# A change to a kernel

A Trainium2 kernel in raw Bass. Each change is traced through the code before it is run; then its result is given, and at the end why.

## The inputs

From the reference program:

~~~python
kernel_name = 'mk_adj_resnorm_d1_adj_r2_7b90ea'
_drawn_inputs = setup_inputs
def setup_inputs(seed: int=0):
    np.random.seed(seed)
    _w = jnp.asarray
    def _rec_inputs():
        import jax
        import jax.numpy as jnp
        _gk = jax.random.key(seed)
        x = -0.000929 + 1 * jax.random.normal(jax.random.fold_in(_gk, 1), (1354, 256), jnp.float32)
        _w = (1.0 + jnp.arange(1354, dtype=jnp.float32)) ** (-0.5)
        _w = _w / _w.mean()
        _pij = jnp.clip(0.0118168 * _w[:, None] * _w[None, :], 0.0, 1.0)
        _a = jax.random.uniform(jax.random.fold_in(_gk, 2), (1354, 1354)) < _pij
        _af = _a.astype(jnp.float32)
        _af = _af * jax.random.uniform(jax.random.fold_in(_gk, 3), (1354, 1354), jnp.float32, 0.05, 5.22011)
        adj = _af
        return (x, adj)
    x, adj = _rec_inputs()
    def _L0_gnn_setup():
        import jax, jax.numpy as jnp
        import numpy as np
        N = 1024
        HID = 256
        H = 8
        key = jax.random.key(seed)
        ks = jax.random.split(key, 8)
        x = jax.random.normal(ks[0], (N, HID), dtype=jnp.float32)
        sp = jax.random.normal(ks[1], (N, N), dtype=jnp.float32)
        zero_mask = jax.random.uniform(ks[2], (N, N)) < 0.2
        spatial_encoding = jnp.where(zero_mask, 0.0, sp)
        edge_encoding = jax.random.normal(ks[3], (N, N), dtype=jnp.float32)
        s = 1.0 / np.sqrt(HID)
        Wq = jax.random.normal(ks[4], (HID, HID * H), dtype=jnp.float32) * s
        Wk = jax.random.normal(ks[5], (HID, HID * H), dtype=jnp.float32) * s
        Wv = jax.random.normal(ks[6], (HID, HID * H), dtype=jnp.float32) * s
        Wout = jax.random.normal(ks[7], (HID * H, HID), dtype=jnp.float32) * (1.0 / np.sqrt(HID * H))
        return {'x': x, 'spatial_encoding': spatial_encoding, 'edge_encoding': edge_encoding, 'Wq': Wq, 'Wk': Wk, 'Wv': Wv, 'Wout': Wout}
    _L0_gnn_all = _L0_gnn_setup()
    _L0_gnn_in = {k: v for k, v in _L0_gnn_all.items() if k in ('Wq', 'Wk', 'Wv', 'Wout')}
    del _L0_gnn_all
    return {'x': x, 'adj': adj, 'L0_gnn_Wq': _L0_gnn_in['Wq'], 'L0_gnn_Wk': _L0_gnn_in['Wk'], 'L0_gnn_Wv': _L0_gnn_in['Wv'], 'L0_gnn_Wout': _L0_gnn_in['Wout']}
def setup_inputs(seed=0):
    import zlib
    import numpy as np
    out = dict(_drawn_inputs(seed))
    spreads = {}
    factors = {}
    for name, (base, spread) in spreads.items():
        noise = np.random.default_rng([zlib.crc32(name.encode()), seed]).standard_normal(out[name].shape)
        drawn = base * np.exp(spread * noise) if base else spread * noise
        out[name] = jnp.asarray(drawn.astype(out[name].dtype))
    for name, factor in factors.items():
        out[name] = (out[name] * factor).astype(out[name].dtype)
    return out
~~~

## The kernel

This version passes the check below. Parts that the changes do not touch are left out, as marked.

~~~python
import concourse.bass as bass
from concourse import mybir
from contextlib import ExitStack
FP32 = mybir.dt.float32
F32R = mybir.dt.float32r
BF16 = mybir.dt.bfloat16
ACT = mybir.ActivationFunctionType
ALU = mybir.AluOpType
N = 1354
D = 256
H = 8
P = 128
C = H
DC = D // P
TILES = -(-N // P)
NP = TILES * P
LAST = N - (TILES - 1) * P
PARTS = 3
STEP = (N - 1) // PARTS
WIN = STEP + 1
FLAT = N * C
BANK = 512
CG = 4
SQ = 32
BLOCKS = -(-N // SQ)
NB = BLOCKS * SQ
QK_SETS = 2 * DC * C // CG
USES = QK_SETS // 2
# ... lines 29 to 32 left out
V_BUFS = 5
TERMS = ((0, 0), (0, 1), (1, 0))
SPANS = ((0, 512), (512, 1024), (1024, N))
HALVES = ((0, 5), (5, TILES))
MASKED = 1e30
# ... lines 38 to 46 stand in the diff
WIDE = tuple(SQ * t for t in TOGETHER)
COLS = tuple(min(4 * w, N - f) for w, f in zip(WIDE, FIRST))
MOST = max(COLS)
SHUFFLE = 8 * 16
SHUFFLE_LAST = 8 * 16
def place(t):
    j = min(t // 2, GROUPS - 1)
    return j, t - 2 * j
# ... lines 55 to 59 left out
def begun(i):
    return attended(i)[0]
def program(nc, x, adj, wq, wk, wv, wout, y):
# ... lines 63 to 66 left out
    class Region:
        at = base
        def __init__(self, size):
            size = -(-size // 32) * 32
            self.start, self.end = Region.at, Region.at + size
            Region.at = self.end
            self.next = self.start
        def put(self, name, shape, dt):
            size = 2 if dt == BF16 else 4
            for s in shape[1:]:
                size *= s
            size = -(-size // 32) * 32
            assert self.next + size <= self.end, name
            t = nc.alloc_sbuf_tensor_at(name, shape, dt, offset=self.next)
            self.next += size
            return t
        def again(self, skip=0):
            self.next = self.start + skip
            return self
    keep = Region(13312)
    acct = keep.put("acct", [P, DC, N], FP32)
# ... lines 88 to 104 left out
    v_out = [keep.put(f"v_out{b}", [P, BANK], FP32) for b in range(V_BUFS)]
    assert keep.next <= keep.start + 4 * DC * N
    r = Region(LANDS * C * D * 4)
    land = [r.put(f"land{b}", [P, C * D], FP32) for b in range(LANDS)]
    r.again()
    edge = [r.put(f"edge{b}", [P, N], FP32) for b in range(EDGES)]
    kraw = r.put("kraw", [P, DC, N], FP32)
    mark = r.next - r.start
# ... lines 113 to 119 stand in the diff
    k2 = [r.put(f"k_{s}", [P, DC, N], F32R) for s in ("hi", "lo")]
    turned = [r.put(f"turned{b}", [P, BLOCKS * WIDE[-1]], FP32) for b in range(2)]
    prob = [r.put(f"prob{b}", [P, NB], FP32) for b in range(2)]
    r = Region(2 * TILES * MOST * 4 + 32 + 2 * TILES * D * 4 + 2 * DC * MOST * 4 + 64)
    xt2 = [r.put(f"xt_{s}", [P, DC, N], F32R) for s in ("hi", "lo")]
    wv2 = [r.put(f"wv_{s}", [P, DC, C * D], F32R) for s in ("hi", "lo")]
    r.again()
    pt_hi_t = r.put("pt_hi", [P, TILES, MOST], F32R)
    pt_lo_1 = r.put("pt_lo1", [P, TILES, MOST], F32R)
    v2 = [r.put(f"v_{s}", [P, TILES, D], F32R) for s in ("hi", "lo")]
    o2 = [r.put(f"o_{s}", [P, DC, MOST], F32R) for s in ("hi", "lo")]
# ... lines 131 to 134 left out
    r.again()
    qraw = r.put("qraw", [P, DC, NP], FP32)
    vraw = r.put("vraw", [P, TILES, D], FP32)
    pt_lo_0 = r.put("pt_lo0", [P, TILES, MOST], F32R)
    wo2 = [r.put(f"wo_{s}", [P, DC, D], F32R) for s in ("hi", "lo")]
    wo_raw = r.put("wo_raw", [P, DC, D], FP32)
# ... lines 141 to 147 stand in the diff
        sets = [ps[:, 4 * s * BANK:4 * (s + 1) * BANK].rearrange("p (c n) -> p c n", c=4) for s in range(2)]
        score = ps[:, 0:N]
        o_ps = ps[:, 4 * BANK:6 * BANK].rearrange("p (c n) -> p c n", c=DC)
        y_ps = ps[:, 6 * BANK:8 * BANK].rearrange("p (c n) -> p c n", c=DC)
# ... lines 152 to 167 stand in the diff
        xt_hi, xt_ready = sem("xt_hi"), sem("xt_ready")
        w_loaded = [sem(f"w_loaded{b}") for b in range(LANDS)]
        w_hi, w_ready = sem("w_hi"), sem("w_ready")
        set_full = [sem(f"set_full{s}") for s in range(2)]
        set_free = [sem(f"set_free{s}") for s in range(2)]
        spilled = [sem(f"spilled{i}") for i in range(BUFS)]
        v_full, v_free = sem("v_full"), sem("v_free")
        v_spilled = [sem(f"v_spilled{i}") for i in range(V_BUFS)]
# ... lines 176 to 180 left out
        prob_clear, pt_clear = sem("prob_clear"), sem("pt_clear")
        k_loaded, q_loaded, v_loaded, wo_loaded = sem("k_loaded"), sem("q_loaded"), sem("v_loaded"), sem("wo_loaded")
        k_hi, k_lo, q_hi, q_ready = sem("k_hi"), sem("k_lo"), sem("q_hi"), sem("q_ready")
        v_hi, v_lo, wo_hi, wo_ready = sem("v_hi"), sem("v_lo"), sem("wo_hi"), sem("wo_ready")
# ... lines 185 to 187 left out
        end_turned, end_hi, end_lo = sem("end_turned"), sem("end_hi"), sem("end_lo")
        moved = [sem(f"moved{b}") for b in range(2)]
        moved_last = [sem(f"moved_last{b}") for b in range(2)]
        pt_hi, pt_lo, av_done = sem("pt_hi"), sem("pt_lo"), sem("av_done")
        o_hi, o_lo, y_done, y_added = sem("o_hi"), sem("o_lo"), sem("y_done"), sem("y_added")
        x_again, rows_turned, z_made = sem("x_again"), sem("rows_turned"), sem("z_made")
# ... lines 194 to 202 left out
        def pieces():
            half = C * D // 2
            cut = [(0, k, g * half, (g + 1) * half) for g in range(2) for k in range(DC)]
            cut += [(m, k, 0, C * D) for m in (1, 2) for k in range(DC)]
            for n, piece in enumerate(cut):
                yield *piece, n % LANDS, n // LANDS
# ... lines 209 to 216 stand in the diff
        EDGE_ORDER = [(n + EDGES) % TILES for n in range(TILES)]
        def edge_rows(t):
            j, s = place(t)
            for a in range(4):
                n0 = FIRST[j] + WIDE[j] * a + SQ * s
                if n0 < N:
# ... lines 223 to 230 left out
            return b, E_IN[b] + 16 * (i // EDGES)
        HEAD_SPILLS = 2 * DC
        def head_spilled(engine):
            for b in range(BUFS):
                engine.wait_ge(spilled[b], 16 * len(range(b, HEAD_SPILLS, BUFS)))
        def by_blocks(g):
            return WIDE[g % GROUPS] - (SQ if g == GROUPS * H - 1 else 0)
        def end_piece(n):
            k0, k1, bank = ENDS[n]
# ... lines 240 to 246 stand in the diff
                engine.wait_ge(spilled[b], 16 * len(range(b, SPILLS, BUFS)))
        block = ctx.enter_context(nc.Block())
        @block.sync
        def _(sp):
# ... lines 251 to 274 left out
            for part in range(PARTS):
                for m, dc, cg, s, u in groups():
# ... lines 277 to 280 left out
                    for s in range(2):
                        sp.wait_ge(set_free[s], part * USES + u + 1)
# ... lines 283 to 290 left out
                        head_spilled(sp)
                        sp.dma_start(kraw[:, :, :], kscr[:, :, 0:N]).then_inc(k_loaded, 16)
# ... lines 293 to 305 stand in the diff
                             ).then_inc(v_loaded, 16)
                sp.dma_start(vraw[0:LAST, TILES - 1, :], vscr[h * N + (TILES - 1) * P:(h + 1) * N, :]
                             ).then_inc(v_loaded, 16)
            def load_wout(h):
                sp.dma_start(wo_raw[:, :, :], wout[h * D:(h + 1) * D, :].rearrange("(c p) n -> p c n", p=P)
                             ).then_inc(wo_loaded, 16)
# ... lines 312 to 320 stand in the diff
                    for q in range(4):
                        nb = len(range(q, BLOCKS, 4))
                        sp.dma_start(dst[SQ * q:SQ * q + SQ, 0:nb, a * WIDE[j]:a * WIDE[j] + w],
                                     src[SQ * a:SQ * a + SQ, q:BLOCKS:4, 0:w]).then_inc(moved[g % 2], 16)
            for b in range(EDGES):
                sp.wait_ge(e_stored[b], 16 * len(range(b, TILES, EDGES)))
            for i in range(H * TILES):
                h, t = i // TILES, i % TILES
                j, s = place(t)
# ... lines 330 to 341 left out
                if t == 7 and h < H - 1:
                    sp.wait_ge(q_ready, TILES * (h + 1))
                    sp.dma_start(qraw[:, :, 0:N], qscr[:, :, (h + 1) * N:(h + 2) * N]).then_inc(q_loaded, 16)
                if i == END - 1 or s == TOGETHER[j] - 1 and i < END:
# ... lines 346 to 352 stand in the diff
                        sp.wait_ge(v_lo, 2 * (h + 1))
                        if h == 0:
                            values_spilled(sp, V_PIECES)
# ... lines 356 to 359 left out
                elif t == 6:
                    sp.wait_ge(v_lo, 2 * H)
# ... lines 362 to 364 left out
            for t in range(TILES):
                rows = min(P, N - t * P)
# ... lines 367 to 370 left out
        def _(pool):
# ... lines 372 to 414 left out
            def split_v(h, half):
                k0, k1 = HALVES[half]
                pool.wait_ge(v_hi, 2 * h + half + 1)
                nc.gpsimd.tensor_tensor(v2[1][:, k0:k1, :], vraw[:, k0:k1, :], v2[0][:, k0:k1, :].bitcast(FP32),
                                        ALU.subtract).then_inc(v_lo, 1)
            def split_wo(h):
                pool.wait_ge(wo_loaded, 16 * (h + 1))
                if h > 0:
                    pool.wait_ge(y_done, GROUPS * h)
                for c in range(DC):
                    nc.gpsimd.tensor_tensor(wo2[0][:, c, :], wo_raw[:, c, :],
                                            zeros[:, :, :].rearrange("p c n -> p (c n)"), ALU.add).then_inc(wo_hi, 1)
                pool.wait_ge(wo_hi, DC * (h + 1))
                nc.gpsimd.tensor_tensor(wo2[1][:, :, :], wo_raw[:, :, :], wo2[0][:, :, :].bitcast(FP32),
                                        ALU.subtract).then_inc(wo_ready, 1)
            split_q(0)
            split_q(1)
            pool.wait_ge(q_ready, 2)
            spilled_all(pool)
            nc.gpsimd.memset(pt_lo_t[0][3 * SQ:P, TILES - 1, :].bitcast(FP32), 0.0).then_inc(pt_clear, 1)
            pool.wait_ge(pt_clear, 1)
# ... lines 436 to 445 stand in the diff
                    for q in range(4):
                        nb = len(range(q, BLOCKS, 4))
                        pool.dma_start(dst[SQ * q:SQ * q + SQ, 0:nb, a * WIDE[j]:a * WIDE[j] + w],
# ... lines 449 to 465 stand in the diff
                    shuffle_last(GROUPS * h + t // 2 - 1)
            shuffle_last(GROUPS * H - 1)
        @block.scalar
        def _(act):
            def split_x(i):
                n0, n1 = xt_nodes[i]
                act.wait_ge(x_turned, i + 1)
                nc.scalar.activation(xt2[0][:, :, n0:n1], xtp[i], ACT.Copy).then_inc(xt_hi, 1)
            split_x(0)
            for n, (m, k, c0, c1, b, use) in enumerate(pieces()):
# ... lines 476 to 480 left out
                nc.scalar.activation(w2[m][0][:, k, c0:c1], land[b][:, c0:c1], ACT.Copy).then_inc(w_hi, 1)
# ... lines 482 to 491 left out
            def split_k(h, c):
                n0, n1 = SPANS[c]
# ... lines 494 to 496 left out
                nc.scalar.activation(k2[0][:, :, n0:n1], kraw[:, :, n0:n1], ACT.Copy).then_inc(k_hi, 1)
            def evacuate(n):
                rows, bank = min(P, N - n // CG * P), n if n < 4 else 4 + n % 4
                act.wait_ge(v_full, n + 1)
                if n >= V_BUFS:
                    act.wait_ge(v_spilled[n % V_BUFS], 16 * (n // V_BUFS))
                nc.scalar.activation(v_out[n % V_BUFS][0:rows, :], ps[0:rows, bank * BANK:(bank + 1) * BANK], ACT.Copy
                                     ).then_inc(v_free, 1)
            for s in range(2):
# ... lines 506 to 513 stand in the diff
                act.wait_ge(biased, i + 1)
                nc.scalar.activation(prob[b][:, 0:N], prob[b][:, 0:N], ACT.Exp, bias=nmin[:, b:b + 1],
# ... lines 516 to 518 left out
            def normalise(i):
                b = i % 2
                act.wait_ge(rden_ready, i + 1)
                nc.scalar.activation(prob[b][:, 0:N], prob[b][:, 0:N], ACT.Copy, scale=rden[:, b:b + 1]
                                     ).then_inc(normed, 1)
            def high(g, half):
                k0, k1 = HALVES[half]
                c = COLS[g % GROUPS]
                act.wait_ge(moved[g % 2], SHUFFLE * (g // 2 + 1))
# ... lines 528 to 534 stand in the diff
                act.wait_ge(av_done, 2 * g + 2)
                if g > 0:
                    act.wait_ge(y_done, g)
                nc.scalar.activation(o2[0][:, :, 0:c], o_ps[:, :, 0:c], ACT.Copy).then_inc(o_hi, 1)
            def values_high(h, half):
                k0, k1 = HALVES[half]
                act.wait_ge(v_loaded, 32 * (h + 1))
                if h > 0:
                    act.wait_ge(av_done, 2 * (GROUPS * h - 1) + half + 1)
                else:
                    act.wait_ge(v_full, V_PIECES)
# ... lines 546 to 574 stand in the diff
                    evacuate(n)
            def end_high(n):
                got, hi, _ = end_piece(n)
                act.wait_ge(end_turned, min(n, 1) + 1)
                act.wait_ge(pt_lo, 2 * (GROUPS * H - 1) + min(n, 1) + 1)
                nc.scalar.activation(hi, got, ACT.Copy).then_inc(end_hi, 1)
            def deviation(t0, t1):
                act.wait_ge(mean_done, t1)
                nc.scalar.activation(std[:, t0:t1], mv[:, t0:t1, 1], ACT.Sqrt, bias=eps[:, :]).then_inc(std_done, 1)
# ... lines 584 to 597 stand in the diff
                n0, n1 = xt_nodes[i]
                dve.wait_ge(xt_hi, i + 1)
                nc.vector.tensor_tensor(xt2[1][:, :, n0:n1], xtp[i], xt2[0][:, :, n0:n1].bitcast(FP32), ALU.subtract
                                        ).then_inc(xt_ready, 1)
            split_x(0)
            for n, (m, k, c0, c1, b, use) in enumerate(pieces()):
# ... lines 604 to 609 left out
                nc.vector.tensor_tensor(w2[m][1][:, k, c0:c1], land[b][:, c0:c1],
                                        w2[m][0][:, k, c0:c1].bitcast(FP32), ALU.subtract).then_inc(w_ready, 1)
# ... lines 612 to 653 left out
            def turn_blocks(i):
                h, t = i // TILES, i % TILES
                j, s = place(t)
                g = GROUPS * h + j
                dst = turned[g % 2][:, 0:BLOCKS * WIDE[j]].rearrange("p (b w) -> p b w", w=WIDE[j])
                dve.wait_ge(normed, i + 1)
                if g >= 2:
                    dve.wait_ge(moved[g % 2], SHUFFLE * (g // 2))
                    dve.wait_ge(moved_last[g % 2], SHUFFLE_LAST * (g // 2))
                nc.vector.transpose(dst[:, :, SQ * s:SQ * s + SQ],
                                    prob[i % 2][:, :].rearrange("p (b w) -> p b w", w=SQ)).then_inc(blocked, 1)
            def low(g, half):
# ... lines 666 to 674 stand in the diff
                nc.vector.tensor_tensor(o2[1][:, :, 0:c], o_ps[:, :, 0:c], o2[0][:, :, 0:c].bitcast(FP32),
                                        ALU.subtract).then_inc(o_lo, 1)
            def add(g):
                j = g % GROUPS
                n0, c = FIRST[j], COLS[j]
                dve.wait_ge(y_done, g + 1)
                to = acct[:, :, n0:n0 + c]
                if g == 0:
                    values_spilled(dve, V_PIECES)
                if g < GROUPS:
                    nc.vector.tensor_copy(to, y_ps[:, :, 0:c]).then_inc(y_added, 1)
                else:
                    dve.wait_ge(y_added, g)
                    nc.vector.tensor_tensor(to, y_ps[:, :, 0:c], to, ALU.add).then_inc(y_added, 1)
            for c in range(3):
                split_k(0, c)
            for i in range(H * TILES):
                h, t = i // TILES, i % TILES
                bias(i)
# ... lines 694 to 714 stand in the diff
                if i == END - 1:
                    turn_blocks(i)
            def end_low(n):
                got, hi, lo = end_piece(n)
# ... lines 719 to 748 stand in the diff
            def finish(n, t0, t1):
                dve.wait_ge(std_done, n + 1)
                nc.vector.reciprocal(rstd[:, t0:t1], std[:, t0:t1]).then_inc(rstd_done, 1)
                dve.wait_ge(rstd_done, n + 1)
                for t in range(t0, t1):
                    rows = min(P, N - t * P)
# ... lines 755 to 784 stand in the diff
            for i, tiles in enumerate((range(EARLY_X), range(EARLY_X, TILES))):
                if i == 0:
# ... lines 787 to 789 left out
                for k in range(DC):
                    for t in tiles:
                        rows, at = min(P, N - t * P), (t - tiles[0]) * P
                        last = nc.tensor.transpose(xtp[i][:, k, at:at + rows], xraw[0:rows, t, k * P:(k + 1) * P],
                                                   ident[0:rows, 0:rows])
                last.then_inc(x_turned, 1)
            for part in range(PARTS):
                for m, dc, cg, s, u in groups():
                    if (m, dc) == (0, 0):
                        pe.wait_ge(xt_ready, cg + 1)
                    if part * USES + u > 0:
                        pe.wait_ge(set_free[s], part * USES + u)
                    for k in range(DC):
                        if part == 0 and (m, dc) == (0, 0):
                            pe.wait_ge(w_ready, cg * DC + k + 1)
                        elif part == 0 and (dc, cg) == (0, 0):
                            pe.wait_ge(w_ready, K_PIECES + (m - 1) * DC + k + 1)
                        for c in range(CG):
                            col = (CG * cg + c) * D + dc * P
                            for n, (a, b) in enumerate(TERMS):
                                last = nc.tensor.matmul(sets[s][:, c, 0:WIN], w2[m][a][:, k, col:col + P],
# ... lines 811 to 831 stand in the diff
                if i == 0:
                    pe.wait_ge(v_free, CG)
                else:
                    pe.wait_ge(biased, i)
                for c, (n0, n1) in enumerate(SPANS):
                    if t == 0:
                        pe.wait_ge(k_lo, 3 * h + c + 1)
                    for n, (dc, (a, b)) in enumerate((dc, ab) for dc in range(DC) for ab in TERMS):
                        last = nc.tensor.matmul(score[:, n0:n1], q2[i % 2][a][:, dc, :], k2[b][:, dc, n0:n1],
                                                start=n == 0, stop=n == 5)
                last.then_inc(scored, 1)
            def attend(g, k0, k1):
                h, c = g // GROUPS, COLS[g % GROUPS]
                if k0 == 0:
                    if g == 0:
                        pe.wait_ge(v_free, V_PIECES)
                    else:
                        pe.wait_ge(o_lo, g)
                for k in range(k0, k1):
                    for half in range(2):
                        if k == max(k0, HALVES[half][0]) and k < HALVES[half][1]:
                            pe.wait_ge(v_lo, 2 * h + half + 1)
                            pe.wait_ge(pt_lo, 2 * g + half + 1)
# ... lines 855 to 861 stand in the diff
                                                    start=k == 0 and n == 0, stop=k == TILES - 1 and n == 2)
                    if k + 1 in (HALVES[0][1], TILES):
                        last.then_inc(av_done, 1)
            def project(g):
                h, c = g // GROUPS, COLS[g % GROUPS]
                pe.wait_ge(o_lo, g + 1)
                pe.wait_ge(wo_ready, h + 1)
                if g > 0:
                    pe.wait_ge(y_added, g)
                for e in range(DC):
                    for n, (d, (a, b)) in enumerate((d, ab) for d in range(DC) for ab in TERMS):
                        last = nc.tensor.matmul(y_ps[:, e, 0:c], wo2[a][:, d, e * P:(e + 1) * P], o2[b][:, d, 0:c],
# ... lines 874 to 886 stand in the diff
                                                   acct[:, e, t * P:t * P + rows], ident[:, :])
                last.then_inc(rows_turned, 1)
            for i in range(H * TILES):
# ... lines 890 to 897 stand in the diff
                    attend(g, k0, k1)
            def turn_end():
                pe.wait_ge(normed, END + 1)
                for n, (k0, k1, bank) in enumerate(ENDS):
                    for k in range(k0, k1):
                        rows, at = min(P, N - k * P), bank * BANK + (k - k0) * END_ROWS
                        last = nc.tensor.transpose(ps[0:rows, at:at + END_ROWS],
                                                   prob[END % 2][0:END_ROWS, k * P:k * P + rows],
# ... lines 906 to 938 stand in the diff
    from concourse.bass_utils import run_bass_kernel_spmd as run
# ... lines 940 to 949 left out
~~~

## The check

Each version is built for the chip and then run in the instruction-level simulator with its race detector on. The run must end, and the outputs must be finite and agree with the reference within bounds. A version can fail by a data race, a semaphore race, a deadlock, NaN or inf, wrong values, a read of memory that it has not written, or a refusal by the build. The simulator fills memory that was never written with NaN and refuses most reads of bytes that still belong to an earlier tile.

## Change 1, to the kernel above

~~~diff
--- before.py
+++ after.py
@@ -38,9 +38,10 @@
 FLOOR = 1e6
 NOFLOOR = 3e38
 EPS = 1e-5
-V_FIRST = 0
-V_BEHIND = ((1, 2, 3, 4), (5, 6, 7, 8), (9,), (10,))
 V_PIECES = CG * TILES
+V_AHEAD = 2 * CG
+V_BEHIND = (range(8, 20), range(20, 36), range(36, 40), range(40, 42), range(42, V_PIECES))
+V_SOON = len(V_BEHIND) - 1
 GROUPS = 5
 FIRST = tuple(2 * P * j for j in range(GROUPS))
 TOGETHER = (2, 2, 2, 2, 3)
@@ -113,7 +114,7 @@
     q2 = [[r.put(f"q_{s}{b}", [P, DC, P], F32R) for s in ("hi", "lo")] for b in range(2)]
     r.again(mark)
     absent = r.put("absent", [P, N], BF16)
-    r = Region(2 * 10848 + 2 * BLOCKS * WIDE[-1] * 4 + 2 * NB * 4)
+    r = r2 = Region(2 * 10848 + 2 * BLOCKS * WIDE[-1] * 4 + 2 * NB * 4)
     wk2 = [r.put(f"wk_{s}", [P, DC, C * D], F32R) for s in ("hi", "lo")]
     wq2 = [r.put(f"wq_{s}", [P, DC, C * D], F32R) for s in ("hi", "lo")]
     r.again()
@@ -141,7 +142,11 @@
     r.again()
     z = r.put("z", [P, TILES, D], FP32)
     xrow = r.put("xrow", [P, TILES, D], FP32)
+    r2.again(2 * 10848)
+    pt_lo_2 = r2.put("pt_lo2", [P, TILES, MOST], F32R)
     pt_lo_t = [pt_lo_0, pt_lo_1]
+    def pt_lo_of(g):
+        return pt_lo_2 if g == GROUPS * H - 1 else pt_lo_t[g % 2]
     w2 = (wk2, wq2, wv2)
     with ExitStack() as ctx:
         ps = ctx.enter_context(nc.psum_tensor("ps", [P, 8 * BANK], FP32))
@@ -152,16 +157,13 @@
         xtp = [ps[:, 0:2 * BANK].rearrange("p (k n) -> p k n", k=DC)[:, :, 0:EARLY_X * P],
                ps[:, 4 * BANK:8 * BANK].rearrange("p (k n) -> p k n", k=DC)[:, :, 0:N - EARLY_X * P]]
         xt_nodes = ((0, EARLY_X * P), (EARLY_X * P, N))
-        PAIRS = ((0, 1), (2, 3), (4, 5), (6, 7), (8,), (9,), (10,))
-        PAIR_BANK = (3, 3, 0, 1, 2, 3, 0)
+        LOTS = ((0, 1), (8, 9), (10,), (2, 3), (4, 5), (6, 7))
+        LOT_BANK = (3, 3, 3, 0, 3, 0)
         END = H * TILES - 1
         END_ROWS = 3 * SQ
         ENDS = ((0, 5, 0), (5, 10, 1), (10, 11, 2))
-        ROW_BLOCKS = ((0, P), (P, 2 * P), (2 * P, COLS[-1]))
-        BLOCK_BANK = (6, 7, 1)
-        def block_y(b):
-            n0, n1 = ROW_BLOCKS[b]
-            return ps[:, BLOCK_BANK[b] * BANK:BLOCK_BANK[b] * BANK + DC * (n1 - n0)].rearrange("p (c n) -> p c n", c=DC)
+        LAST_TILES = (8, 9, 10)
+        LAST_BANK = (6, 7, 2)
         def sem(name):
             return ctx.enter_context(nc.semaphore(name))
         x_early, x_loaded, ident_made, x_turned = sem("x_early"), sem("x_loaded"), sem("ident_made"), sem("x_turned")
@@ -209,8 +211,6 @@
         K_PIECES = 2 * DC
         PIECES = K_PIECES + 2 * DC
         SPILLS = PARTS * 2 * DC
-        def v_pieces(t):
-            return range(CG * t, CG * t + CG)
         def values_spilled(engine, pieces):
             for b in range(V_BUFS):
                 engine.wait_ge(v_spilled[b], 16 * len(range(b, pieces, V_BUFS)))
@@ -240,7 +240,7 @@
             rows = min(P, N - k0 * P)
             got = ps[0:rows, bank * BANK:bank * BANK + (k1 - k0) * END_ROWS].rearrange("p (k a i) -> p k a i", a=3, i=SQ)
             hi, lo = (p[0:rows, k0:k1, 0:3 * WIDE[-1]].rearrange("p k (a w) -> p k a w", a=3)[:, :, :, 2 * SQ:3 * SQ]
-                      for p in (pt_hi_t, pt_lo_t[(GROUPS * H - 1) % 2]))
+                      for p in (pt_hi_t, pt_lo_2))
             return got, hi, lo
         def spilled_all(engine):
             for b in range(BUFS):
@@ -293,13 +293,14 @@
                     if n == SPILLS - 3:
                         sp.wait_ge(spilled[0], 16 * len(range(0, SPILLS, BUFS)))
                         sp.dma_start(qraw[:, :, 0:N], qscr[:, :, 0:N]).then_inc(q_loaded, 16)
-            def store_values(t):
+            def store_values(n):
+                t, c = n // CG, n % CG
                 rows = min(P, N - t * P)
                 to = vscr[t * P * C:(t * P + rows) * C, :].rearrange("(p c e) d -> p c (e d)", c=CG, e=C // CG)
-                for c, n in enumerate(v_pieces(t)):
-                    sp.wait_ge(v_free, n + 1)
-                    sp.dma_start(to[:, c, :], v_out[n % V_BUFS][0:rows, :]).then_inc(v_spilled[n % V_BUFS], 16)
-            store_values(V_FIRST)
+                sp.wait_ge(v_free, n + 1)
+                sp.dma_start(to[:, c, :], v_out[n % V_BUFS][0:rows, :]).then_inc(v_spilled[n % V_BUFS], 16)
+            for n in range(V_AHEAD):
+                store_values(n)
             def load_values(h):
                 sp.dma_start(vraw[:, 0:TILES - 1, :],
                              vscr[h * N:h * N + (TILES - 1) * P, :].rearrange("(k p) d -> p k d", p=P)
@@ -312,9 +313,12 @@
             def shuffle(g):
                 j = g % GROUPS
                 src = turned[g % 2][:, 0:BLOCKS * WIDE[j]].rearrange("p (b w) -> p b w", w=WIDE[j])
-                dst = pt_lo_t[g % 2][:, :, :].bitcast(FP32)
+                dst = pt_lo_of(g)[:, :, :].bitcast(FP32)
                 sp.wait_ge(pt_clear, min(g, 1) + 1)
-                if g >= 2:
+                if g == GROUPS * H - 1:
+                    sp.wait_ge(moved[0], SHUFFLE * (g // 2 + 1))
+                    sp.wait_ge(moved_last[0], SHUFFLE_LAST * (g // 2 + 1))
+                elif g >= 2:
                     sp.wait_ge(av_done, 2 * (g - 2) + 2)
                 for a in range(2):
                     w = min(by_blocks(g), COLS[j] - a * WIDE[j])
@@ -346,7 +350,7 @@
                     sp.wait_ge(blocked, i + 1)
                     shuffle(GROUPS * h + j)
                 if h < H - 1:
-                    if t == 1:
+                    if t == (5 if h == 0 else 1):
                         sp.wait_ge(k_lo, 3 * (h + 1))
                         sp.dma_start(kraw[:, :, :], kscr[:, :, (h + 1) * N:(h + 2) * N]).then_inc(k_loaded, 16)
                     if t == 6:
@@ -436,10 +440,13 @@
             def shuffle_last(g):
                 h, j = g // GROUPS, g % GROUPS
                 src = turned[g % 2][:, 0:BLOCKS * WIDE[j]].rearrange("p (b w) -> p b w", w=WIDE[j])
-                dst = pt_lo_t[g % 2][:, :, :].bitcast(FP32)
+                dst = pt_lo_of(g)[:, :, :].bitcast(FP32)
                 pool.wait_ge(blocked, min(END, h * TILES + 2 * j + TOGETHER[j]))
                 pool.wait_ge(pt_clear, min(g, 1) + 1)
-                if g >= 2:
+                if g == GROUPS * H - 1:
+                    pool.wait_ge(moved[0], SHUFFLE * (g // 2 + 1))
+                    pool.wait_ge(moved_last[0], SHUFFLE_LAST * (g // 2 + 1))
+                elif g >= 2:
                     pool.wait_ge(av_done, 2 * (g - 2) + 2)
                 for a in (2, 3):
                     w = min(by_blocks(g), COLS[j] - a * WIDE[j])
@@ -449,17 +456,15 @@
                                        src[SQ * a:SQ * a + SQ, q:BLOCKS:4, 0:w]).then_inc(moved_last[g % 2], 16)
             for i in range(H * TILES):
                 h, t = i // TILES, i % TILES
-                if i == len(V_BEHIND):
+                if i == V_SOON:
                     pool.wait_ge(v_full, V_PIECES)
                     pool.wait_ge(q_ready, i + 2)
                     nc.gpsimd.memset(pt_lo_t[1][3 * SQ:P, TILES - 1, :].bitcast(FP32), 0.0).then_inc(pt_clear, 1)
                     pool.wait_ge(pt_clear, 2)
                 if i + 2 < H * TILES:
                     split_q(i + 2)
-                if t in (4, 5) and i != 5:
+                if t in (4, 5) and h > 0:
                     split_v(h, t - 4)
-                if i == 4:
-                    split_v(h, 1)
                 if t == 5:
                     split_wo(h)
                 if t % 2 == 0 and t < TILES - 1 and GROUPS * h + t // 2 > 0:
@@ -506,8 +511,9 @@
                 act.wait_ge(set_full[s], PARTS * USES)
             for c in range(3):
                 split_k(0, c)
-                evacuate(v_pieces(V_FIRST)[c])
-            evacuate(v_pieces(V_FIRST)[3])
+                evacuate(c)
+            for n in range(3, V_AHEAD):
+                evacuate(n)
             act.wait_ge(consts, 3)
             def exp(i):
                 b = i % 2
@@ -528,7 +534,7 @@
                 act.wait_ge(moved_last[g % 2], SHUFFLE_LAST * (g // 2 + 1))
                 if g > 0:
                     act.wait_ge(av_done, 2 * (g - 1) + half + 1)
-                nc.scalar.activation(pt_hi_t[:, k0:k1, 0:c], pt_lo_t[g % 2][:, k0:k1, 0:c].bitcast(FP32), ACT.Copy
+                nc.scalar.activation(pt_hi_t[:, k0:k1, 0:c], pt_lo_of(g)[:, k0:k1, 0:c].bitcast(FP32), ACT.Copy
                                      ).then_inc(pt_hi, 1)
             def product_high(g):
                 c = COLS[g % GROUPS]
@@ -546,29 +552,34 @@
                 nc.scalar.activation(v2[0][:, k0:k1, :], vraw[:, k0:k1, :], ACT.Copy).then_inc(v_hi, 1)
             for i in range(H * TILES):
                 h, t = i // TILES, i % TILES
-                if t in (4, 5) and i != 5:
+                if t in (4, 5) and h > 0:
                     values_high(h, t - 4)
-                if i == 4:
-                    values_high(h, 1)
                 if (t == 0 or t % 2 == 1 and t >= 3) and begun(i) >= 0:
                     high(begun(i), 1)
                 if t == TILES - 1 and h < H - 1:
                     for c in range(3):
                         split_k(h + 1, c)
-                behind = [n for t0 in V_BEHIND[i] for n in v_pieces(t0)] if i < len(V_BEHIND) else []
+                behind = V_BEHIND[i] if i < len(V_BEHIND) else ()
                 for n in behind[:1]:
                     evacuate(n)
+                if i == END:
+                    high(begun(i) + 1, 0)
+                if i == V_SOON:
+                    for n in behind[1:]:
+                        evacuate(n)
+                    behind = ()
+                    values_high(0, 0)
+                    high(0, 0)
                 exp(i)
+                if i == V_SOON:
+                    values_high(0, 1)
                 for n in behind[1:3]:
                     evacuate(n)
-                if i == END:
-                    normalise(i)
                 if t in (2, TILES - 1) and begun(i) >= 0:
                     product_high(begun(i))
-                if t % 2 == 0 and t >= 2 and begun(i + 1) >= 0:
+                if t % 2 == 0 and t >= 2 and i not in (V_SOON, END) and begun(i + 1) >= 0:
                     high(begun(i + 1), 0)
-                if i < END:
-                    normalise(i)
+                normalise(i)
                 if t in (4, 6, 8) and begun(i) >= 0:
                     product_high(begun(i))
                 for n in behind[3:]:
@@ -584,14 +595,15 @@
             g = GROUPS * H - 1
             high(g - 1, 1)
             high(g, 0)
+            end_high(0)
+            product_high(g - 1)
             high(g, 1)
-            for n in range(3):
-                end_high(n)
-            product_high(g - 1)
-            deviation(0, TILES - 3)
+            end_high(1)
+            end_high(2)
+            deviation(0, LAST_TILES[0])
             product_high(g)
-            for b in range(3):
-                deviation(TILES - 3 + b, TILES - 2 + b)
+            for t in LAST_TILES:
+                deviation(t, t + 1)
         @block.vector
         def _(dve):
             def split_x(i):
@@ -666,9 +678,14 @@
                 k0, k1 = HALVES[half]
                 c = COLS[g % GROUPS]
                 dve.wait_ge(pt_hi, 2 * g + half + 1)
-                p = pt_lo_t[g % 2][:, k0:k1, 0:c]
+                p = pt_lo_of(g)[:, k0:k1, 0:c]
                 nc.vector.tensor_tensor(p, p.bitcast(FP32), pt_hi_t[:, k0:k1, 0:c].bitcast(FP32), ALU.subtract
                                         ).then_inc(pt_lo, 1)
+            def values_low(half):
+                k0, k1 = HALVES[half]
+                dve.wait_ge(v_hi, half + 1)
+                nc.vector.tensor_tensor(v2[1][:, k0:k1, :], vraw[:, k0:k1, :], v2[0][:, k0:k1, :].bitcast(FP32),
+                                        ALU.subtract).then_inc(v_lo, 1)
             def product_low(g):
                 c = COLS[g % GROUPS]
                 dve.wait_ge(o_hi, g + 1)
@@ -694,21 +711,29 @@
                 if t == TILES - 1 and h < H - 1:
                     for c in range(3):
                         split_k(h + 1, c)
-                if 0 < i < END:
+                if V_SOON <= i < END:
                     turn_blocks(i - 1)
+                if i == V_SOON:
+                    values_low(0)
+                    low(0, 0)
+                if i == V_SOON + 1:
+                    values_low(1)
                 if i == END:
+                    low(begun(i) + 1, 0)
                     denominator(i)
                 if t == TILES - 1 and begun(i) >= 0:
                     product_low(begun(i))
                 if i < END:
                     denominator(i)
+                if i < V_SOON - 1:
+                    turn_blocks(i)
                 if (t == 0 or t % 2 == 1 and t >= 3) and begun(i) >= 0:
                     low(begun(i), 1)
                     if begun(i) > 0:
                         add(begun(i) - 1)
                 if t == 2 and begun(i) >= 0:
                     product_low(begun(i))
-                if t % 2 == 0 and t >= 2 and begun(i + 1) >= 0:
+                if t % 2 == 0 and t >= 2 and i not in (V_SOON, END) and begun(i + 1) >= 0:
                     low(begun(i + 1), 0)
                 if t in (4, 6, 8) and begun(i) >= 0:
                     product_low(begun(i))
@@ -719,30 +744,32 @@
                 dve.wait_ge(end_hi, n + 1)
                 dve.wait_ge(pt_lo, 2 * (GROUPS * H - 1) + min(n, 1) + 1)
                 nc.vector.tensor_tensor(lo, got, hi.bitcast(FP32), ALU.subtract).then_inc(end_lo, 1)
-            def block_low(b):
-                g, (n0, n1) = GROUPS * H - 1, ROW_BLOCKS[b]
-                dve.wait_ge(o_hi, g + 1)
+            def last_low(b):
+                n0 = b * P
+                n1 = min(n0 + P, COLS[-1])
+                dve.wait_ge(o_hi, GROUPS * H)
                 nc.vector.tensor_tensor(o2[1][:, :, n0:n1], o_ps[:, :, n0:n1], o2[0][:, :, n0:n1].bitcast(FP32),
                                         ALU.subtract).then_inc(o_lo, 1)
-            def block_add(b):
-                g, (n0, n1) = GROUPS * H - 1, ROW_BLOCKS[b]
-                dve.wait_ge(y_done, g + b + 1)
-                dve.wait_ge(y_added, g + b)
-                to = acct[:, :, FIRST[-1] + n0:FIRST[-1] + n1]
-                nc.vector.tensor_tensor(to, block_y(b), to, ALU.add).then_inc(y_added, 1)
-            def statistics(n):
-                p = PAIRS[n]
-                t0, t1 = p[0], p[-1] + 1
-                bank = PAIR_BANK[n] * BANK
+            def residual(n):
+                t0, t1 = LOTS[n][0], LOTS[n][-1] + 1
+                bank, rows = LOT_BANK[n] * BANK, min(P, N - t0 * P)
                 dve.wait_ge(rows_turned, n + 1)
                 if n == 0:
                     dve.wait_ge(x_again, 32)
-                rows = min(P, N - t0 * P)
                 nc.vector.tensor_tensor(z[0:rows, t0:t1, :],
                                         ps[0:rows, bank:bank + (t1 - t0) * D].rearrange("p (t d) -> p t d", d=D),
                                         xrow[0:rows, t0:t1, :], ALU.add).then_inc(z_made, 1)
-                dve.wait_ge(z_made, n + 1)
-                for t in p:
+            def last_residual(b):
+                t = LAST_TILES[b]
+                bank, rows = LAST_BANK[b] * BANK, min(P, N - t * P)
+                dve.wait_ge(y_done, GROUPS * H + b)
+                dve.wait_ge(z_made, len(LOTS) + b)
+                nc.vector.tensor_tensor(z[0:rows, t, :], ps[0:rows, bank:bank + D], z[0:rows, t, :], ALU.add
+                                        ).then_inc(z_made, 1)
+            def statistics(tiles, made):
+                dve.wait_ge(z_made, made)
+                for t in tiles:
+                    rows = min(P, N - t * P)
                     nc.vector.bn_stats(stats[0:rows, t, :], z[0:rows, t, :]).then_inc(stat_done, 1)
                     dve.wait_ge(stat_done, t + 1)
                     nc.vector.bn_aggr(mv[0:rows, t, :], stats[0:rows, t, :]).then_inc(mean_done, 1)
@@ -755,30 +782,30 @@
                     nc.vector.tensor_scalar(z[0:rows, t, :], z[0:rows, t, :], mv[0:rows, t, 0:1],
                                             rstd[0:rows, t:t + 1], ALU.subtract, ALU.mult).then_inc(z_normed, 1)
             g = GROUPS * H - 1
+            residual(0)
             low(g - 1, 1)
             add(g - 2)
-            statistics(0)
+            statistics(LOTS[0], 1)
             low(g, 0)
+            end_low(0)
+            residual(1)
+            product_low(g - 1)
             low(g, 1)
-            for n in range(3):
-                end_low(n)
-            product_low(g - 1)
-            statistics(1)
+            end_low(1)
+            end_low(2)
+            residual(2)
             add(g - 1)
-            statistics(2)
-            statistics(3)
-            finish(0, 0, TILES - 3)
+            for n in (3, 4, 5):
+                residual(n)
+                statistics(LOTS[n], n + 1)
+            finish(0, 0, LAST_TILES[0])
             for b in range(3):
-                block_low(b)
-            block_add(0)
-            block_add(1)
-            statistics(4)
-            block_add(2)
-            statistics(5)
-            finish(1, TILES - 3, TILES - 2)
-            statistics(6)
-            finish(2, TILES - 2, TILES - 1)
-            finish(3, TILES - 1, TILES)
+                last_low(b)
+            for b in range(3):
+                last_residual(b)
+                statistics(LAST_TILES[b:b + 1], len(LOTS) + b + 1)
+            for b in range(3):
+                finish(b + 1, LAST_TILES[b], LAST_TILES[b] + 1)
         @block.tensor
         def _(pe):
             pe.wait_ge(ident_made, 2)
@@ -811,21 +838,21 @@
                                                         xt2[b][:, k, part * STEP:part * STEP + WIN],
                                                         start=k == 0 and n == 0, stop=k == DC - 1 and n == 2)
                     last.then_inc(set_full[s], 1)
-            def values(t):
-                rows = min(P, N - t * P)
-                for c, n in enumerate(v_pieces(t)):
-                    bank = n if n < 4 else 4 + n % 4
-                    if n in (0, 4):
-                        pe.wait_ge(set_free[n // 4], PARTS * USES)
-                    if n >= 8:
-                        pe.wait_ge(v_free, n - 3)
-                    for m, (k, (a, b)) in enumerate((k, ab) for k in range(DC) for ab in TERMS):
-                        last = nc.tensor.matmul(ps[0:rows, bank * BANK:(bank + 1) * BANK],
-                                                xt2[a][:, k, t * P:t * P + rows],
-                                                wv2[b][:, k, c * BANK:(c + 1) * BANK], start=m == 0, stop=m == 5)
-                    last.then_inc(v_full, 1)
+            def values(n):
+                t, c = n // CG, n % CG
+                rows, bank = min(P, N - t * P), n if n < 4 else 4 + n % 4
+                if n in (0, 4):
+                    pe.wait_ge(set_free[n // 4], PARTS * USES)
+                if n >= 8:
+                    pe.wait_ge(v_free, n - 3)
+                for m, (k, (a, b)) in enumerate((k, ab) for k in range(DC) for ab in TERMS):
+                    last = nc.tensor.matmul(ps[0:rows, bank * BANK:(bank + 1) * BANK],
+                                            xt2[a][:, k, t * P:t * P + rows],
+                                            wv2[b][:, k, c * BANK:(c + 1) * BANK], start=m == 0, stop=m == 5)
+                last.then_inc(v_full, 1)
             pe.wait_ge(w_ready, PIECES)
-            values(V_FIRST)
+            for n in range(V_AHEAD):
+                values(n)
             def scores(i):
                 h, t = i // TILES, i % TILES
                 pe.wait_ge(q_ready, i + 1)
@@ -855,7 +882,7 @@
                             if g == GROUPS * H - 1:
                                 pe.wait_ge(end_lo, (1, 3)[half])
                     rows = min(P, N - k * P)
-                    high, low = (p[0:rows, k, 0:c] for p in (pt_hi_t, pt_lo_t[g % 2]))
+                    high, low = (p[0:rows, k, 0:c] for p in (pt_hi_t, pt_lo_of(g)))
                     for d in range(DC):
                         for n, (a, p) in enumerate(((0, high), (0, low), (1, high))):
                             last = nc.tensor.matmul(o_ps[:, d, 0:c], v2[a][0:rows, k, d * P:(d + 1) * P], p,
@@ -874,13 +901,15 @@
                                                 start=n == 0, stop=n == 5)
                 last.then_inc(y_done, 1)
             def rows_back(n):
-                bank = PAIR_BANK[n] * BANK
-                pe.wait_ge(y_added, GROUPS * (H - 1) + n + 1)
-                if n in (1, 5, 6):
-                    pe.wait_ge(z_made, {1: 1, 5: 2, 6: 3}[n])
-                if n in (2, 3, 4):
-                    pe.wait_ge(end_lo, n - 1)
-                for at, t in enumerate(PAIRS[n]):
+                bank = LOT_BANK[n] * BANK
+                pe.wait_ge(y_added, GROUPS * (H - 1) + place(LOTS[n][0])[0] + 1 - (GROUPS if n in (1, 2) else 0))
+                if n in (1, 2):
+                    pe.wait_ge(z_made, n)
+                if n == 3:
+                    pe.wait_ge(end_lo, 1)
+                if n > 3:
+                    pe.wait_ge(z_made, n - 1)
+                for at, t in enumerate(LOTS[n]):
                     rows = min(P, N - t * P)
                     for e in range(DC):
                         last = nc.tensor.transpose(ps[0:rows, bank + at * D + e * P:bank + at * D + (e + 1) * P],
@@ -890,8 +919,8 @@
                 g, k0, k1 = attended(i)
                 scores(i)
                 if i < len(V_BEHIND):
-                    for t in V_BEHIND[i]:
-                        values(t)
+                    for n in V_BEHIND[i]:
+                        values(n)
                 if k0 == 0 and g > 0:
                     project(g - 1)
                 if g >= 0:
@@ -906,33 +935,32 @@
                                                    ident[0:END_ROWS, 0:END_ROWS])
                     if n in (0, 2):
                         last.then_inc(end_turned, 1)
-            def project_block(b):
-                g, (n0, n1) = GROUPS * H - 1, ROW_BLOCKS[b]
-                pe.wait_ge(o_lo, g + b + 1)
-                pe.wait_ge(y_added, g)
-                pe.wait_ge(z_made, 4)
-                for e in range(DC):
-                    for n, (d, (a, p)) in enumerate((d, ab) for d in range(DC) for ab in TERMS):
-                        last = nc.tensor.matmul(block_y(b)[:, e, :], wo2[a][:, d, e * P:(e + 1) * P],
-                                                o2[p][:, d, n0:n1], start=n == 0, stop=n == 5)
+            def project_rows(b):
+                n0 = b * P
+                n1 = min(n0 + P, COLS[-1])
+                bank = LAST_BANK[b] * BANK
+                pe.wait_ge(o_lo, GROUPS * H + b)
+                pe.wait_ge(y_added, GROUPS * H - 1)
+                for n, (d, (a, p)) in enumerate((d, ab) for d in range(DC) for ab in TERMS):
+                    last = nc.tensor.matmul(ps[0:n1 - n0, bank:bank + D], o2[a][:, d, n0:n1], wo2[p][:, d, :],
+                                            start=n == 0, stop=n == 5)
                 last.then_inc(y_done, 1)
             g = GROUPS * H - 1
             rows_back(0)
             project(g - 2)
+            attend(g - 1, 0, HALVES[0][1])
             turn_end()
-            attend(g - 1, 0, TILES)
             rows_back(1)
+            attend(g - 1, HALVES[1][0], TILES)
             rows_back(2)
+            rows_back(3)
             project(g - 1)
             attend(g, 0, HALVES[0][1])
-            rows_back(3)
+            rows_back(4)
+            rows_back(5)
             attend(g, HALVES[1][0], TILES)
-            project_block(0)
-            project_block(1)
-            rows_back(4)
-            project_block(2)
-            rows_back(5)
-            rows_back(6)
+            for b in range(3):
+                project_rows(b)
 def kernel(x, adj, L0_gnn_Wq, L0_gnn_Wk, L0_gnn_Wv, L0_gnn_Wout):
     import numpy as np
     import concourse.bacc as bacc
~~~

### Trace

1. Hunks in order.
   - Constants: `V_AHEAD = 8`; `V_BEHIND` is now ranges of pieces 8-19, 20-35, 36-39, 40-41, 42-43; `V_SOON = 4`.
   - SBUF: `r2` names the turned/prob region; `pt_lo_2` is placed in it and used for g=39.
   - PSUM maps: `LOTS`/`LOT_BANK`, `LAST_TILES`/`LAST_BANK`; `end_piece` uses `pt_lo_2`.
   - SP: piecewise `store_values`, new waits for shuffle 39, head 1's `kraw` load moved to t=5.
   - Pool: the same waits, and no `split_v` at h=0.
   - ACT: eight evacuations ahead, i=4 and END reordered, tail reordered.
   - DVE: `values_low`, `turn_blocks` timing, residual/statistics split, `last_low`, `last_residual`.
   - PE: `values(n)`, `pt_lo_of`, `rows_back`, `project_rows`, tail order.

2. Does `pt_lo_2` fit? TILES=11, MOST=330, so 14520 bytes, padded to 14528. It starts at 21696 and ends at 36224. `turned[0]` covers 21696 to 38208 (43*96*4=16512). It overlays `turned[0]`, not `turned[1]`, `prob` or `k2`, and nothing grows.

3. Who still uses `turned[0]`? The last even group is 38; g=39 reads `turned[1]`. SP and Pool both wait `moved[0] >= 128*20` and `moved_last[0] >= 128*20`. Even groups 0..38 are 20 uses of 8 DMAs, so those are exactly the full totals. All reads of `turned[0]` have landed, and `blocked` ordered its last transpose before them. `shuffle_last(38)` is issued in Pool's t=8 trip, before `shuffle_last(39)`, so the wait is reachable.

4. Does `high(39, ·)` read unwritten bytes of `pt_lo_2`? `by_blocks(39)=64` leaves columns 64-95, 160-191 and 256-287 unshuffled, and q=3 gives ten blocks, leaving partitions 96-127 of tile 10. No memset names `pt_lo_2`. However `turned[0]` was written over all 128 partitions and all 16512 bytes by the three transposes of g=34 (WIDE 96), from cleared or real `prob` rows, so the bytes are finite. The middle columns are replaced by `end_high`/`end_low`, and `attend` reads only 74 rows of tile 10. Values are unaffected.

5. Value pieces. `values(0..7)` use banks 0-3 and 4-7; pieces from 8 wait `v_free >= n-3`, the previous holder of the bank. `scores(0)` waits `v_free >= 4`, freeing banks 0-2. ACT evacuates 0,1,2 around `split_k`, then 3..7; 5..7 wait for stores 0..2, which SP issues at once. The in-loop store call is in left-out lines. Each `v_spilled` semaphore has at most one store in flight, because evacuation n+5 waits for store n.

6. Can the start deadlock? In trip 1, ACT evacuates 20, runs exp, evacuates 21 and 22, then normalises; those need stores 15..17, belonging to trip 0. DVE's `turn_blocks(1)` then gets `normed=2`. `turn_blocks` runs for 0,1,2 in their own trips and 3 in trip 4: no gap or repeat. SP's `shuffle(1)` waits `blocked >= 4` and `pt_clear >= 2`. The latter needs `v_full=44`, where `values(43)` needs `v_free >= 40`, from ACT trip 2. `scores(4)` needs `q_ready >= 5` and `biased >= 4`. No ring forms.

7. Trip 4. ACT evacuates 42, 43, then `values_high(0,0)` (v_full 44, so `xt2`/`wv2` are free to overwrite), `high(0,0)`, exp(4), `values_high(0,1)`. DVE does bias(4), turn 3, `values_low(0)`, `low(0,0)`, denominator(4). `high(0,0)` needs the shuffles of g=0, issued after `blocked=2`. Orders match. `values_low(1)` is in trip 5, before `low(0,1)`. `v_lo` gets 1 and 2 from DVE; Pool's first increment needs `v_hi >= 3`, which lies behind `av_done >= 9` and hence PE's `v_lo >= 2` wait. No mixed increments.

8. END. The tail starts with `high(g-1,1)`, so `high(begun(END)+1,0)` is `high(38,0)`, with begun 37. It waits `av_done >= 75`, from PE's attend of g=37, which does not need exp(END). DVE takes `low(38,0)` before denominator(END); ACT takes `high(38,0)` before exp(END). The two queues agree.

9. Tail on PE: rb0, project 37, attend 38 first half (`pt_lo` 77), `turn_end` (`normed` 88), rb1 (`z_made` 1), attend 38 rest (`pt_lo` 78), rb2, rb3 (`end_lo` 1), project 38 (`o_lo` 39), attend 39 first half (`pt_lo` 79), rb4 (`z_made` 3), rb5 (`y_added` 39, `z_made` 4), the rest (`end_lo` 3), `project_rows`. DVE reaches residual(2) after `low(39,1)` and the end pieces. These need `product_high(38)` and `high(39,1)`, both fed by `av_done` 78 from before rb2. add(38) needs project 38 only; residual(3) gives `z_made` 4 before rb5. ACT's `deviation(0,8)` needs tiles 0..7, all supplied by lots before attend 39's second half. No circle.

10. PSUM reuse. Bank 3 holds lots 0,1,2,4, each waiting for the previous residual (`z_made` 1,2,3). Bank 0 holds end piece 0, then lot 3 behind `end_lo` 1, then lot 5 behind `z_made` 4. Bank 2 holds end piece 2 until `end_lo` 3. Banks 6 and 7 are freed by `y_added` 39. By the Trainium skill's PSUM page two engines must not touch one bank and quadrant together; every handover here has a semaphore.

11. Is the sum for tiles 8-10 right? Lots 1 and 2 wait `y_added >= 35+4+1-5 = 35`, all of group 4 for heads 0..6. Head 7 comes from `project_rows`: out[row, col] = o2ᵀ·wo2 over d, with the three TERMS and start at n==0, [rows,256] in a bank. Ranges are 0-128, 128-256, 256-330, giving 128, 128, 74 rows, matching the tiles. `add(39)` is absent and no longer needed. Lots 3, 4, 5 wait for 37, 38, 39, their own last adds.

12. Counts. `o_lo` becomes 40,41,42 and `project_rows(b)` waits 40+b. `y_done` becomes 40,41,42 and `last_residual(b)` waits 40+b. `z_made` is 6, then 7,8,9, matched by `len(LOTS)+b+1`. Statistics visit tiles 0,1,2..7,8,9,10, so `stat_done >= t+1` and `mean_done` hold. Four deviations pair with four finishes. `z` covers dead `qraw`; `xrow` is awaited by `x_again >= 32` at residual(0).

13. `pt_hi` end columns: `end_high(0)` follows `high(39,0)` and waits `pt_lo >= 79`, so `low(39,0)` has read them. `end_low(0)` follows `low(39,0)` on DVE with the same wait. The half-1 pieces wait `pt_lo >= 80`. PE waits `end_lo` 1 and 3 before reading. Closed.

14. No fault was found. The riskiest new access is the shuffle into `pt_lo_2` over `turned[0]`, closed by `sp.wait_ge(moved[0], SHUFFLE * (g // 2 + 1))` and its `moved_last` partner. The residual risk is in the left-out store/load lines and in the stale bytes of step 4. The forecast is a pass.

Verdict before the run: it passes the check (chance of passing: 83 in 100).

### Result

The version read memory that it had not written, or went out of bounds.

~~~text
RuntimeError: Attempt to read data for sbuf tensor pt_lo2_116 (id: 73) accessed memory that's potentially conflicting with
  - turned0_90 (line 81, 
~~~

## Trying a fix

Step 4 located these bytes but wrongly excused them. The message, cut after `line 81`, refuses a read of `pt_lo2_116` (id 73) over `turned0_90`: finite contents do not transfer ownership. Pool must write `pt_lo_2` after the last read of `turned[0]` and before both halves of shuffle 39.

~~~diff
--- before.py
+++ after.py
@@ -319,4 +319,5 @@
                     sp.wait_ge(moved[0], SHUFFLE * (g // 2 + 1))
                     sp.wait_ge(moved_last[0], SHUFFLE_LAST * (g // 2 + 1))
+                    sp.wait_ge(pt_clear, 3)
                 elif g >= 2:
                     sp.wait_ge(av_done, 2 * (g - 2) + 2)
@@ -470,4 +471,8 @@
                 if t % 2 == 0 and t < TILES - 1 and GROUPS * h + t // 2 > 0:
                     shuffle_last(GROUPS * h + t // 2 - 1)
+            pool.wait_ge(moved[0], SHUFFLE * (GROUPS * H // 2))
+            pool.wait_ge(moved_last[0], SHUFFLE_LAST * (GROUPS * H // 2))
+            nc.gpsimd.memset(pt_lo_2[:, :, :].bitcast(FP32), 0.0).then_inc(pt_clear, 1)
+            pool.wait_ge(pt_clear, 3)
             shuffle_last(GROUPS * H - 1)
         @block.scalar
~~~

The memset gives every byte of `pt_lo_2` to that tensor. Both queues issue shuffle 39 only after `pt_clear` reaches 3, and the memset waits for 128*20 on each of `moved[0]` and `moved_last[0]`. Those counts need only groups up to 38, so no circle forms. The third increment follows Pool's own wait for 2. The remaining risk is a second fault in the reordered tail that the refusal hid; a pass is likely. Chance of passing: 85 in 100.

The patched version passed the check.

The run confirms that the patched version passes; it was not run on a chip. The message names the two tensors but no byte range; that the bytes are the gaps of step 4 comes from the code. By the code, the memset changes no product and only quiets the check. `high` and `low` of group 39 still read its zeros. In the skipped columns, the results on the rows that `attend` reads are then overwritten by `end_high` and `end_low`; partitions 96 to 127 of tile 10 keep theirs and no product reads them. "Pool must write `pt_lo_2`" is too strong, since another engine could write the bytes. By the code, a memset of the gaps alone, the tail partitions of tile 10 included, should satisfy the ownership rule too; that was not run. Clearing the whole tensor adds order: the SP half of shuffle 39 now waits for it.

## Why change 1 failed

The check states the rule: the simulator refuses most reads of bytes that still belong to an earlier tile. Before the change, group 29 had filled the skipped columns of `pt_lo_t[1]` at full width, and a memset had covered its tail partitions.

By the code, only the checker objects: group 34 had filled all of `turned[0]`, the `moved` waits order the reuse, and no stale value reaches a product.

The trace in hindsight. Step 4 went wrong. It found the exact bytes, even noting that "No memset names `pt_lo_2`", then closed on "the bytes are finite" and "Values are unaffected". The values argument holds by the code, but it does not answer the ownership rule. Holding the shuffled widths 64, 64, 64 and 42 and the 330 columns that `high` reads against that rule would have settled it. Step 14 demoted this to residual risk beside the `moved` waits, which order the reuse but write nothing. The patched version adds the missing write.

Step 8's "begun 37" rests on `attended`, whose body is not printed.

To carry over. When a group is moved to a new buffer laid over an old one, compare the full extent of each whole-width read with the writes made under the new name, partial widths and tail partitions included. Finite old bytes, or a later overwrite of the result, do not satisfy this ownership check.
